# A change to a kernel

A Trainium2 kernel in Tile for eight cores. Each change is traced through the code before it is run; then its result is given, and at the end why.

## The inputs

From the reference program:

~~~python
kernel_name = 'mk_decoder_postln_d1_seqx_r8_5964ca'
~~~

The reference program's inputs, by name, type and shape, before any split over the cores:

~~~text
x: bfloat16 [4, 256, 512]
ctx_4096: bfloat16 [4, 1601, 512]
L0_attn_Wq: bfloat16 [512, 16, 32]
L0_attn_bq: bfloat16 [16, 32]
L0_attn_Wk: bfloat16 [512, 16, 8]
L0_attn_bk: bfloat16 [16, 8]
L0_attn_Wv: bfloat16 [512, 16, 8]
L0_attn_bv: bfloat16 [16, 8]
L0_xattn_Wq: bfloat16 [512, 4096]
L0_xattn_Wk: bfloat16 [512, 1024]
L0_xattn_Wv: bfloat16 [512, 1024]
L0_xattn_Wo: bfloat16 [4096, 512]
L0_xattn_q_norm_w: bfloat16 [128]
L0_xattn_k_norm_w: bfloat16 [128]
L0_ffn_router_weight: bfloat16 [64, 512]
L0_ffn_router_bias: bfloat16 [64]
L0_ffn_expert_bias: bfloat16 [64, 512]
~~~

## The kernel

This version passes the check below. Parts that the changes do not touch are left out, as marked.

~~~python
import concourse.bass as bass
import concourse.tile as tile
from concourse import mybir
from concourse.masks import make_identity
F32 = mybir.dt.float32
BF = mybir.dt.bfloat16
ALU = mybir.AluOpType
ACTF = mybir.ActivationFunctionType
AX = mybir.AxisListType
B, S, E = 4, 256, 512
NCTX = 1601
NKV = NCTX + S
HD = 128
NH = 4
G = 4
KT_START = [i * 128 for i in range(13)] + [NCTX, NCTX + 128]
KT_SIZE = [128] * 12 + [65, 128, 128]
NKT = 15
LN_EPS = 1e-5
RMS_EPS = 1e-6
def input_shard_spec():
    bat = ("core_a", "core_b")
    return {
        "x": (bat, "hbm", None),
        "ctx_4096": (bat, None, None),
        "L0_xattn_Wq": (None, "hbm"),
        "L0_xattn_Wk": (None, "hbm"),
        "L0_xattn_Wv": (None, "hbm"),
        "L0_xattn_Wo": ("hbm", None),
    }
def kernel(tc, ins, outs):
# ... lines 32 to 37 left out
    with es:
        cst = es.enter_context(tc.sbuf_pool(name="cst", bufs=1))
        big = es.enter_context(tc.sbuf_pool(name="big", bufs=1))
        wk = es.enter_context(tc.sbuf_pool(name="wk", bufs=2))
        pp = es.enter_context(tc.sbuf_pool(name="pp", bufs=6))
        ps = es.enter_context(tc.psum_pool(name="ps", bufs=1))
        def psS():
            return ps.tile([128, 2, 512], F32, name="psS", tag="S", bufs=2)
        def psO(t, dt=F32):
            return ps.tile([128, 512], dt, name=f"psO{t}", tag=f"O{t}", bufs=1)
        def psM(shape, dt=F32):
            return ps.tile(shape, dt, name="psM", tag="M", bufs=2)
        nc.scalar.preload_act_table_set("natural_log_exp_and_others")
        ident = cst.tile([128, 128], BF, name="ident")
        make_identity(nc, ident[:])
        ones_m = cst.tile([128, 128], BF, name="ones_m")
        nc.gpsimd.memset(ones_m[:], 1.0 / 128.0)
        ones_1 = cst.tile([128, 128], BF, name="ones_1")
        nc.gpsimd.memset(ones_1[:], 1.0)
        onec = cst.tile([128, 1], BF, name="onec")
# ... lines 58 to 60 left out
        x_nat = big.tile([128, E], BF, name="x_nat")
        swq = big.tile([128, 4, 16, 32], BF, name="swq")
        swk = big.tile([128, 4, 16, 8], BF, name="swk")
        swv = big.tile([128, 4, 16, 8], BF, name="swv")
        wk_sb = big.tile([128, 4, 512], BF, name="wk_sb")
        wv_sb = big.tile([128, 4, 512], BF, name="wv_sb")
        kvT = [big.tile([128, 4, 512], BF, name=f"kvT{g}") for g in range(3)]
        ctx12 = big.tile([128, E], BF, name="ctx12")
        def load_T(g):
            for c in range(4):
                nc.sync.dma_start(out=kvT[g][:, c, :], in_=ctx_d[g * 512:(g + 1) * 512, c * 128:(c + 1) * 128], transpose=True)
        ctx0 = big.tile([128, 4, E], BF, name="ctx0")
        for i in range(2):
            nc.sync.dma_start(out=ctx0[:, 2 * i:2 * i + 2, :], in_=ctx_d[i * 256:i * 256 + 256, :].rearrange("(t p) e -> p t e", p=128))
        for hp in range(2):
# ... lines 76 to 83 left out
        bq_bc = cst.tile([128, 128, 4], BF, name="bq_bc")
        nc.gpsimd.dma_start(out=bq_bc[:], in_=ins["L0_attn_bq"][:].rearrange("d (h g) -> (d h) g", g=4).partition_broadcast(128))
        bk_bc = cst.tile([128, 128], BF, name="bk_bc")
        nc.gpsimd.dma_start(out=bk_bc[:], in_=ins["L0_attn_bk"][:].rearrange("d h -> (d h)").partition_broadcast(128))
        bv_bc = cst.tile([128, 16, 8], BF, name="bv_bc")
# ... lines 89 to 91 left out
        qnw = cst.tile([128, 2], BF, name="qnw")
        nc.gpsimd.dma_start(out=qnw[:, 0:1], in_=ins["L0_xattn_q_norm_w"][:].rearrange("(p o) -> p o", o=1))
        nc.gpsimd.dma_start(out=qnw[:, 1:2], in_=ins["L0_xattn_k_norm_w"][:].rearrange("(p o) -> p o", o=1))
        rb_bc = cst.tile([128, 64], BF, name="rb_bc")
        nc.gpsimd.dma_start(out=rb_bc[:], in_=ins["L0_ffn_router_bias"][:].partition_broadcast(128))
        rw_nat = cst.tile([64, 512], BF, name="rw_nat")
        nc.gpsimd.dma_start(out=rw_nat[:], in_=ins["L0_ffn_router_weight"][:])
        eb_sb = cst.tile([64, 512], BF, name="eb_sb")
        nc.gpsimd.dma_start(out=eb_sb[:], in_=ins["L0_ffn_expert_bias"][:])
        wq_sb = big.tile([128, 4, 2048], BF, name="wq_sb")
# ... lines 102 to 104 left out
        wo_sb = big.tile([128, 16, 512], BF, name="wo_sb")
# ... lines 106 to 108 left out
        nw = cst.tile([128, 1], F32, name="nw")
        nc.vector.tensor_tensor(out=nw[:], in0=qnw[:, 0:1], in1=qnw[:, 1:2], op=ALU.mult)
        epsc = {}
        for nm_, v_ in (("ln", LN_EPS), ("rms", RMS_EPS), ("rms128", 128 * RMS_EPS)):
            e_ = cst.tile([128, 1], F32, name="eps_" + nm_)
            nc.gpsimd.memset(e_[:], v_)
            epsc[nm_] = e_
        def rsqrt(o, i, eps, p=128, scale=1.0):
            nc.scalar.activation(o, i, ACTF.Ln, bias=epsc[eps][:p], scale=scale)
            nc.scalar.activation(o, o, ACTF.Exp, scale=-0.5)
        def layernorm(dst, src, p):
            st = wk.tile([128, 6], F32, name="ln_st")
            nc.vector.bn_stats(st[:p], src)
            mv = wk.tile([128, 2], F32, name="ln_mv")
            nc.vector.bn_aggr(mv[:p], st[:p])
            rs = wk.tile([128, 1], F32, name="ln_rs")
            rsqrt(rs[:p], mv[:p, 1:2], "ln", p)
            for d in dst:
                nc.vector.tensor_scalar(out=d, in0=src, scalar1=mv[:p, 0:1], scalar2=rs[:p], op0=ALU.subtract, op1=ALU.mult)
        qkvb = cst.tile([128, 384], F32, name="qkvb")
        x1 = big.tile([128, E], F32, name="x1")
        kv12 = big.tile([128, 4, 65], BF, name="kv12")
        xl = [big.tile([128, 4, 128], BF, name=f"xl{t}") for t in range(2)]
        kT = big.tile([128, NH, NKV], BF, name="kT")
        v_sb = big.tile([128, NKT, 512], BF, name="v_sb")
        rk = big.tile([128, NH, NKT], F32, name="rk")
        kss = big.tile([128, NKT, NH], F32, name="kss")
        nc.vector.memset(kss[:, 12, :], 1.0)
        def selfattn(st_ev):
            pq = psO(0)
            for c in range(4):
                lhs = xT[:, c, :]
                for g in range(4):
                    nc.tensor.matmul(pq[:, 0:128], lhsT=lhs, rhs=swq[:, c, :, :].rearrange("p d (h g) -> p d h g", g=4)[:, :, :, g],
                                     start=(c == 0 and g == 0), stop=(c == 3 and g == 3))
            for c in range(4):
                lhs = xT[:, c, :]
                nc.tensor.matmul(pq[:, 128:256], lhsT=lhs, rhs=swk[:, c], start=(c == 0), stop=(c == 3))
            for c in range(4):
                lhs = xT[:, c, :]
                nc.tensor.matmul(pq[:, 256:384], lhsT=lhs, rhs=swv[:, c].rearrange("p e h -> p h e"), start=(c == 0), stop=(c == 3))
            with tc.issue_after(st_ev.ins):
                nc.vector.tensor_reduce(qkvb[:, 0:128], bq_bc[:], axis=AX.X, op=ALU.add)
                nc.vector.tensor_copy(qkvb[:, 128:256], bk_bc[:])
                nc.vector.tensor_copy(qkvb[:, 256:384].rearrange("p (h e) -> p e h", h=8), bv_bc[:])
            qkv = wk.tile([128, 384], BF, name="qkv")
            nc.vector.tensor_tensor(out=qkv[:], in0=pq[:, 0:384], in1=qkvb[:], op=ALU.add)
            q3 = qkv[:, 0:128].rearrange("p (d h) -> p d h", h=8)
            k3 = qkv[:, 128:256].rearrange("p (d h) -> p d h", h=8)
            v3 = qkv[:, 256:384].rearrange("p (h e) -> p h e", e=16)
            pr = wk.tile([128, 16, 16, 8], BF, name="pr", bufs=1)
            nc.vector.tensor_tensor(out=pr[:], in0=q3.unsqueeze(2).to_broadcast([128, 16, 16, 8]),
                                    in1=k3.unsqueeze(1).to_broadcast([128, 16, 16, 8]), op=ALU.mult)
            sc = wk.tile([128, 16, 16], F32, name="sc")
            nc.vector.tensor_reduce(sc[:].rearrange("p d e -> p (d e)"), pr[:].rearrange("p d e h -> p (d e) h"), axis=AX.X, op=ALU.add)
            mx = wk.tile([128, 16], F32, name="mx")
            nc.vector.tensor_reduce(mx[:], sc[:], axis=AX.X, op=ALU.max)
            nc.vector.tensor_tensor(out=sc[:], in0=sc[:], in1=mx[:].unsqueeze(2).to_broadcast([128, 16, 16]), op=ALU.subtract)
            at = wk.tile([128, 16, 16], BF, name="at")
            nc.scalar.activation(at[:], sc[:], ACTF.Exp, scale=0.25)
            sm = wk.tile([128, 16], F32, name="sm")
            nc.vector.tensor_reduce(sm[:], at[:], axis=AX.X, op=ALU.add)
            nc.vector.reciprocal(sm[:], sm[:])
            pr2 = wk.tile([128, 16, 8, 16], BF, name="pr", bufs=1)
            nc.vector.tensor_tensor(out=pr2[:], in0=at[:].unsqueeze(2).to_broadcast([128, 16, 8, 16]),
                                    in1=v3.unsqueeze(1).to_broadcast([128, 16, 8, 16]), op=ALU.mult)
            o = wk.tile([128, 16, 8], F32, name="o")
            nc.vector.tensor_reduce(o[:].rearrange("p d h -> p (d h)"), pr2[:].rearrange("p d h e -> p (d h) e"), axis=AX.X, op=ALU.add)
            nc.vector.tensor_tensor(out=o[:], in0=o[:], in1=sm[:].unsqueeze(2).to_broadcast([128, 16, 8]), op=ALU.mult)
            y = wk.tile([128, E], F32, name="y")
            nc.vector.tensor_tensor(out=y[:].rearrange("p (a g) -> p a g", g=4), in0=x_nat[:].rearrange("p (a g) -> p a g", g=4),
                                    in1=o[:].rearrange("p d h -> p (d h)").unsqueeze(2).to_broadcast([128, 128, 4]), op=ALU.add)
            layernorm([x1b[:], x1[:]], y[:], 128)
        x1b = big.tile([128, E], BF, name="x1b")
        def x1_transposes():
            pt = psM([128, 4, 128], BF)
            for c in range(4):
                nc.tensor.transpose(pt[:, c, :], x1b[:, c * 128:(c + 1) * 128], ident[:])
            nc.scalar.copy(xl[1][:], pt[:])
            pair_send(0, xl[0], xl[1][:])
        rwT = cst.tile([128, 4, 64], BF, name="rwT")
        def kv_src(kt):
            if kt < 12:
                return lambda c: kvT[kt // 4][:, c, (kt % 4) * 128:(kt % 4 + 1) * 128]
            if kt == 12:
                return lambda c: kv12[:, c, :]
            return lambda c: xl[14 - kt][:, c, :]
        def ctx12_T():
            pt = psM([128, 4, 128], BF)
            for c in range(4):
                nc.tensor.transpose(pt[:, c, :65], ctx12[:65, c * 128:(c + 1) * 128], ident[:65, :65])
            nc.scalar.copy(kv12[:], pt[:, :, :65])
        k2s = {}
        def k_proj(kts, g=None):
            lo = KT_START[kts[0]]
            n = sum(KT_SIZE[kt] for kt in kts)
            for hp in range(2):
                pk = psS()
                for j in range(2):
                    h = 2 * hp + j
                    srcs = [(0, n, lambda c: kvT[g][:, c, :])] if g is not None else \
                        [(KT_START[kt] - lo, KT_SIZE[kt], kv_src(kt)) for kt in kts]
                    for o0, sz, f in srcs:
                        for c in range(4):
                            nc.tensor.matmul(pk[:, j, o0:o0 + sz], lhsT=wk_sb[:, c, h * 128:(h + 1) * 128], rhs=f(c), start=(c == 0), stop=(c == 3))
                nc.scalar.copy(kT[:, 2 * hp:2 * hp + 2, lo:lo + n], pk[:, :, :n])
                k2 = pp.tile([128, 2, 512], BF, name="k2", bufs=4)
                nc.gpsimd.tensor_tensor(out=k2[:, :, :n], in0=kT[:, 2 * hp:2 * hp + 2, lo:lo + n], in1=kT[:, 2 * hp:2 * hp + 2, lo:lo + n], op=ALU.mult)
                k2s[kts[0], hp] = k2
        def k_ss(kts):
            lo = KT_START[kts[0]]
            pss = psM([128, 4, NH])
            for j, kt in enumerate(kts):
                o0 = KT_START[kt] - lo
                sz = KT_SIZE[kt]
                for h in range(NH):
                    nc.tensor.matmul(pss[:sz, j, h:h + 1], lhsT=k2s[kts[0], h // 2][:, h % 2, o0:o0 + sz], rhs=onec[:], start=True, stop=True)
            js = list(range(len(kts)))
            if KT_SIZE[kts[0]] < 128:
                nc.vector.tensor_copy(kss[:65, kts[0], :], pss[:65, 0, :])
                js = js[1:]
            nc.vector.tensor_copy(kss[:, kts[js[0]]:kts[js[-1]] + 1, :], pss[:, js[0]:js[-1] + 1, :])
        def v_proj(kts):
            pv = psS()
            for j, kt in enumerate(kts):
                sz = KT_SIZE[kt]
                f = kv_src(kt)
                for c in range(4):
                    nc.tensor.matmul(pv[:sz, j, :], lhsT=f(c), rhs=wv_sb[:, c, :], start=(c == 0), stop=(c == 3))
            sz = KT_SIZE[kts[0]]
            nc.scalar.copy(v_sb[:sz, kts[0]:kts[0] + len(kts), :], pv[:sz, 0:len(kts), :])
        def rk_calc(lo, hi):
            rsqrt(rk[:, :, lo:hi].rearrange("p h k -> p k h"), kss[:, lo:hi, :], "rms128")
        def pair_send(si, dst, src):
            for arm in tc.SwitchCoreId([mybir.EngineType.Pool]):
                peer = arm.logical ^ 1
                ph = logical_to_physical_core_id(peer % TRN2_NUM_CORES_PER_NODE, arm.node_id_4, trn_type="TRN2")
                pa = PhysicalAddress.from_phys(ph)
                mask = get_dma_mask_from_physical(arm.pa.phys, ph)
                cc.remote_dma(dst[:], src, remote_sem=cc.sems[si], pid=pa.pnc, routing_id=arm.pa.rid, dma_engine_mask=mask)
            cc.wait_inc(cc.sems[si], 16, acquire=[dst[:]])
        xT = big.tile([128, 4, 128], BF, name="xT")
        warm = psO(1)
        for _ in range(20):
            nc.tensor.matmul(warm[:, 0:128], lhsT=ones_1[:], rhs=ones_1[:], start=True, stop=True)
        for i in range(4):
            if i % 2 == 0:
                pt = psM([128, 4, 128], BF)[:]
            else:
                pt = psO(i // 2, BF)[:].rearrange("p (c n) -> p c n", c=4)
            for c in range(4):
                nc.tensor.transpose(pt[:, c, :], ctx0[:, i, c * 128:(c + 1) * 128], ident[:])
            st_ev = (nc.scalar.copy, nc.vector.tensor_copy)[i % 2](kvT[0][:, :, i * 128:(i + 1) * 128], pt)
        k_proj([0, 1, 2, 3], 0)
        pt = psM([128, 4, 128], BF)
        for c in range(4):
            nc.tensor.transpose(pt[:, c, :], x_nat[:, c * 128:(c + 1) * 128], ident[:])
        nc.vector.tensor_copy(xT[:], pt[:])
        v_proj([0, 1])
        selfattn(st_ev)
        v_proj([2, 3])
        ctx12_T()
        k_proj([4, 5, 6, 7], 1)
        k_ss([0, 1, 2, 3])
        v_proj([4, 5])
        v_proj([6, 7])
        gath = big.tile([128, 8, E], BF, name="gath")
        nc.gpsimd.memset(gath[:], 0.0)
        x3 = gath[:, 0, :]
        send = big.tile([128, E], BF, name="send")
        recv = big.tile([128, E], BF, name="recv")
        fl_all = big.tile([128, 8, 16], F32, name="fl_all")
        cc_stack = ExitStack()
        cc = cc_stack.enter_context(tc.collective(replica_groups=[list(range(8))], sems=4,
                                                  shared_outs=[xl[0][:], recv[:], gath[:, 1:8, :], fl_all[:]]))
# ... lines 284 to 288 left out
        qT = big.tile([128, NH, 2, 512], BF, name="qT")
        q_st = {}
        def q_part(h, t, g):
# ... lines 292 to 297 left out
            if g == 3:
                qn = pp.tile([128, 512], BF, name="qn", bufs=5)
                nc.vector.tensor_copy(qn[:], pq[:].rearrange("p g n -> p (g n)"))
                q2 = pp.tile([128, 512], BF, name="q2", bufs=4)
                nc.vector.tensor_tensor(out=q2[:], in0=qn[:], in1=qn[:], op=ALU.mult)
                q_st[h, t] = (qn, q2)
        def q_proj(h, t):
            for g in range(4):
                q_part(h, t, g)
        def q_norm(h, t, late=False):
            qn, q2 = q_st[h, t]
            pn = psM([128, 512]) if late else psO(t)
            nc.tensor.matmul(pn[:], lhsT=ones_m[:], rhs=q2[:], start=True, stop=True)
            rq = pp.tile([128, 512], F32, name="rq", tag="rr", bufs=3)
            rsqrt(rq[:], pn[:], "rms")
            nc.vector.scalar_tensor_tensor(out=qT[:, h, t, :], in0=qn[:], scalar=nw[:, 0:1], in1=rq[:], op0=ALU.mult, op1=ALU.mult)
        pt = psM([128, 4, 64], BF)
        for c in range(4):
            nc.tensor.transpose(pt[:, c, :], rw_nat[:, c * 128:(c + 1) * 128], ident[:64, :64])
        nc.vector.tensor_copy(rwT[:], pt[:])
        q_proj(0, 1)
        q_proj(1, 1)
        k_proj([12, 13])
        q_norm(0, 1)
        q_proj(2, 1)
        v_proj([12])
        v_proj([13])
        q_norm(1, 1)
        q_proj(3, 1)
        k_ss([8, 9, 10, 11])
        rk_calc(0, 12)
        q_norm(2, 1)
        q_proj(0, 0)
        q_norm(3, 1)
        k_proj([14])
        k_ss([12, 13])
        q_proj(1, 0)
        q_norm(0, 0)
        v_proj([14])
        q_proj(2, 0)
        q_norm(1, 0)
        k_ss([14])
        rk_calc(12, 15)
        q_proj(3, 0)
        pn_ = psM([128, 64])
        for c in range(4):
            nc.tensor.matmul(pn_[:], lhsT=ones_1[:], rhs=rwT[:, c, :], start=(c == 0), stop=(c == 3))
        nsrw = cst.tile([128, 64], F32, name="nsrw")
        nc.vector.tensor_scalar(out=nsrw[:], in0=pn_[:], scalar1=-1.0, scalar2=None, op0=ALU.mult)
        wacc = big.tile([128, 2, E], F32, name="wacc")
        passes = [(0, (0, 1)), (1, (0, 1)), (2, (0, 1)), (3, (0,)), (3, (1,))]
        items = [(p, kt) for p in range(len(passes)) for kt in range(NKT)]
        st_ = {}
        def emit_S(i):
            p, kt = items[i]
            h, ts = passes[p]
            sz, st = KT_SIZE[kt], KT_START[kt]
            s_ps = psS()
            for j, t in enumerate(ts):
                nc.tensor.matmul(s_ps[:sz, j, :], lhsT=kT[:, h, st:st + sz], rhs=qT[:, h, t, :], start=True, stop=True)
            pt_ = pp.tile([128, 2, 512], BF, name="p", bufs=4)
            n = len(ts)
            nc.scalar.activation(pt_[:sz, :n, :], s_ps[:sz, :n, :], ACTF.Exp, scale=rk[:sz, h, kt:kt + 1])
            st_[i] = pt_
            if kt == 1:
                acc = pp.tile([128, 2, 512], BF, name="acc", bufs=2)
                st_["acc", p] = acc
                nc.vector.tensor_tensor(out=acc[:, :n], in0=st_[i - 1][:, :n], in1=pt_[:, :n], op=ALU.add)
            elif kt > 1 and i != len(items) - 1:
                acc = st_["acc", p]
                nc.vector.tensor_tensor(out=acc[:sz, :n], in0=acc[:sz, :n], in1=pt_[:sz, :n], op=ALU.add)
        def emit_PV(i):
            p, kt = items[i]
            h, ts = passes[p]
            sz = KT_SIZE[kt]
            if kt == 0:
                for t in ts:
                    st_["O", p, t] = psO(t)
            for j, t in enumerate(ts):
                nc.tensor.matmul(st_["O", p, t][:], lhsT=v_sb[:sz, kt, h * 128:(h + 1) * 128], rhs=st_[i][:sz, j, :], start=(kt == 0), stop=(kt == NKT - 1))
        def evac_O(p):
            for t in passes[p][1]:
                oU = pp.tile([128, 512], BF, name="oU", bufs=2)
                nc.vector.tensor_copy(oU[:], st_["O", p, t][:])
                st_["oU", p, t] = oU
        def sums(p):
            for j, t in enumerate(passes[p][1]):
                pz = psM([128, 4])
                for g in range(4):
                    nc.tensor.matmul(pz[:, g:g + 1], lhsT=st_["acc", p][:, j, g * 128:(g + 1) * 128], rhs=onec[:], start=True, stop=True)
                nc.vector.reciprocal(rsum[:, h_of(p, t)], pz[:])
                dg = pp.tile([128, 4, 128], BF, name="dg", bufs=2)
                nc.gpsimd.tensor_tensor(out=dg[:], in0=ident[:].unsqueeze(1).to_broadcast([128, 4, 128]),
                                        in1=rsum[:, h_of(p, t)].unsqueeze(2).to_broadcast([128, 4, 128]), op=ALU.mult)
                st_["dg", p, t] = dg
        def norm(p):
            for j, t in enumerate(passes[p][1]):
                pb = psM([128, 512])
                nc.tensor.matmul(pb[:], lhsT=ones_1[:], rhs=st_["dg", p, t][:].rearrange("p g n -> p (g n)"), start=True, stop=True)
                oT = pp.tile([128, 512], BF, name="oT", bufs=3)
                nc.vector.tensor_tensor(out=oT[:], in0=st_["oU", p, t][:], in1=pb[:], op=ALU.mult)
                st_["oT", p, t] = oT
        rsum = big.tile([128, 8, 4], F32, name="rsum")
        def h_of(p, t):
            return passes[p][0] * 2 + t
        def final_norm(p, t):
            pz = psM([128, 512])
            nc.tensor.matmul(pz[:], lhsT=ones_1[:], rhs=st_["acc", p][:, 0, :], start=True, stop=False)
            nc.tensor.matmul(pz[:], lhsT=ones_1[:], rhs=st_[len(items) - 1][:, 0, :], start=False, stop=True)
            rz = pp.tile([128, 512], F32, name="rz", tag="rr", bufs=3)
            oT = pp.tile([128, 512], BF, name="oT", bufs=3)
            for k in range(2):
                nc.scalar.activation(rz[:, k * 256:k * 256 + 256], pz[:, k * 256:k * 256 + 256], ACTF.Ln)
            for k in range(2):
                nc.scalar.activation(rz[:, k * 256:k * 256 + 256], rz[:, k * 256:k * 256 + 256], ACTF.Exp, scale=-1.0)
            for k in range(2):
                nc.vector.tensor_tensor(out=oT[:, k * 256:k * 256 + 256], in0=st_["O", p, t][:, k * 256:k * 256 + 256], in1=rz[:, k * 256:k * 256 + 256], op=ALU.mult)
            st_["oT", p, t] = oT
        def wo(p, t):
            h, ts = passes[p]
            pw = psM([128, E])
            for g in range(4):
                nc.tensor.matmul(pw[:], lhsT=st_["oT", p, t][:, g * 128:(g + 1) * 128], rhs=wo_sb[:, h * 4 + g, :], start=(g == 0), stop=(g == 3))
            if h == 0:
                if t == 1:
                    nc.vector.tensor_tensor(out=wacc[:, t, :], in0=pw[:], in1=x1[:], op=ALU.add)
                else:
                    nc.vector.tensor_copy(wacc[:, t, :], pw[:])
            elif h < NH - 1:
                nc.vector.tensor_tensor(out=wacc[:, t, :], in0=pw[:], in1=wacc[:, t, :], op=ALU.add)
            return pw
        def tail(pw, x3):
            yb = wk.tile([128, 2, 256], BF, name="yb", bufs=1)
            st = wk.tile([128, 2, 6], F32, name="st2")
            nc.vector.bn_stats(st[:, 0, :], pw[0][:, 0:256])
            nc.scalar.copy(yb[:, 0, :], pw[0][:, 0:256])
            nc.scalar.copy(yb[:, 1, :], pw[1][:, 0:256])
            nc.vector.bn_stats(st[:, 1, :], pw[1][:, 0:256])
            mv = wk.tile([128, 2], F32, name="ln_mv")
            nc.vector.bn_aggr(mv[:], st[:])
            pt = psM([128, 4, 128], BF)
            for c in range(4):
                nc.tensor.transpose(pt[:, c, :], yb[:, c // 2, (c % 2) * 128:(c % 2) * 128 + 128], ident[:])
            yT = wk.tile([128, 4, 128], BF, name="yT", bufs=1)
            nc.vector.tensor_copy(yT[:], pt[:])
            rs = wk.tile([128, 1], F32, name="ln_rs")
# ... lines 444 to 447 left out
            lg = wk.tile([128, 64], F32, name="lg")
            nc.vector.scalar_tensor_tensor(out=lg[:], in0=nsrw[:], scalar=mv[:, 0:1], in1=pl[:, 0:64], op0=ALU.mult, op1=ALU.add)
            nc.vector.scalar_tensor_tensor(out=lg[:], in0=lg[:], scalar=rs[:], in1=rb_bc[:], op0=ALU.mult, op1=ALU.add)
            t8 = wk.tile([128, 8], F32, name="t8")
            nc.vector.max(t8[:], lg[:])
            nm = wk.tile([128, 1], F32, name="nm")
            nc.vector.tensor_scalar(out=nm[:], in0=t8[:, 0:1], scalar1=-1.0, scalar2=None, op0=ALU.mult)
            lr = wk.tile([128, 64], F32, name="lr")
            nc.vector.match_replace(lr[:], t8[:], lg[:], -3.3e38)
            ea = wk.tile([128, 64], F32, name="ea")
            z = wk.tile([128, 1], F32, name="z")
            nc.scalar.activation(ea[:], lg[:], ACTF.Exp, bias=nm[:], accum_out=z[:])
            w = wk.tile([128, 64], BF, name="w")
            ws = wk.tile([128, 1], F32, name="ws")
            nc.vector.scalar_tensor_tensor(out=w[:], in0=lr[:], scalar=-3e38, in1=ea[:], op0=ALU.is_le, op1=ALU.mult, accum_out=ws[:])
            d = wk.tile([128, 1], F32, name="d")
            nc.vector.tensor_scalar(out=d[:], in0=ws[:], scalar1=z[:], scalar2=rs[:], op0=ALU.add, op1=ALU.mult)
            dm = wk.tile([128, 128], BF, name="dm")
# ... lines 466 to 468 left out
            wT = wk.tile([64, 128], BF, name="wT")
            nc.vector.tensor_copy(wT[:], pwt[:])
            rz = wk.tile([128, 1], F32, name="rz1")
            nc.vector.reciprocal(rz[:], z[:])
            rz2 = wk.tile([128, 1], F32, name="rz2")
            nc.vector.tensor_scalar(out=rz2[:], in0=rz[:], scalar1=rz[:], scalar2=None, op0=ALU.mult)
            lrz = wk.tile([128, 1], F32, name="lrz")
            nc.scalar.activation(lrz[:], rz[:], ACTF.Ln)
            pb = (psS(), psS())
            for k in range(2):
                nc.tensor.matmul(pb[k][:, 0, 0:256], lhsT=dm[:], rhs=yb[:, k, :], start=True, stop=False)
            for k in range(2):
                nc.tensor.matmul(pb[k][:, 0, 0:256], lhsT=wT[:], rhs=eb_sb[:, k * 256:k * 256 + 256], start=False, stop=True)
            st3 = wk.tile([128, 2, 6], F32, name="st2")
            for k in range(2):
                nc.vector.bn_stats(st3[:, k, :], pb[k][:, 0, 0:256])
            mv3 = wk.tile([128, 2], F32, name="ln_mv")
            nc.vector.bn_aggr(mv3[:], st3[:])
            rs3 = wk.tile([128, 1], F32, name="ln_rs")
            nc.scalar.activation(rs3[:], mv3[:, 1:2], ACTF.Ln, bias=epsc["ln"][:], scale=rz2[:])
            nc.scalar.activation(rs3[:], rs3[:], ACTF.Exp, scale=-0.5, bias=lrz[:])
            nb = wk.tile([128, 1], F32, name="nb")
            nc.vector.tensor_scalar(out=nb[:], in0=mv3[:, 0:1], scalar1=rs3[:], scalar2=-1.0, op0=ALU.mult, op1=ALU.mult)
            nc.vector.tensor_scalar(out=x3[:, 0:256], in0=pb[0][:, 0, 0:256], scalar1=mv3[:, 0:1], scalar2=rs3[:], op0=ALU.subtract, op1=ALU.mult)
            nc.scalar.activation(x3[:, 256:512], pb[1][:, 0, 0:256], ACTF.Identity, scale=rs3[:], bias=nb[:])
        def true_max_path():
            mt = big.tile([128, 512], F32, name="mt")
            mb = big.tile([128, 512], F32, name="mb")
            acc = big.tile([128, 512], BF, name="facc")
            for h in range(NH):
                for t in range(2):
                    def scores(kt):
                        sz, st = KT_SIZE[kt], KT_START[kt]
                        s_ps = psS()
                        nc.tensor.matmul(s_ps[:sz, 0, :], lhsT=kT[:, h, st:st + sz], rhs=qT[:, h, t, :], start=True, stop=True)
                        return s_ps, sz
# ... lines 505 to 508 left out
                    mtb = wk.tile([128, 512], BF, name="yb", bufs=1)
# ... lines 510 to 513 left out
                    mq = wk.tile([128, 4], F32, name="mq")
                    nc.vector.tensor_reduce(mq[:], pt[:], axis=AX.X, op=ALU.max)
                    dg = pp.tile([128, 4, 128], BF, name="dg", bufs=2)
# ... lines 517 to 522 left out
                    for kt in range(NKT):
                        s_ps, sz = scores(kt)
                        d_ = pp.tile([128, 512], F32, name="rz", tag="rr", bufs=3)
                        nc.vector.scalar_tensor_tensor(out=d_[:sz], in0=s_ps[:sz, 0, :], scalar=rk[:sz, h, kt:kt + 1], in1=mb[:sz], op0=ALU.mult, op1=ALU.subtract)
                        p_ = pp.tile([128, 2, 512], BF, name="p", bufs=4)
# ... lines 528 to 535 left out
                    rz = pp.tile([128, 512], F32, name="rz", tag="rr", bufs=3)
                    nc.vector.reciprocal(rz[:], pz[:])
                    oT = pp.tile([128, 512], BF, name="oT", bufs=3)
# ... lines 539 to 548 left out
            with tc.collective(replica_groups=[list(range(8))], sems=2, shared_outs=[wq_sb[:]]) as c2:
                inc = c2.remote_dma_broadcast_einops(ex[0], send[:], remote_sem=c2.sems[0], repeat="R p f -> S p R f")
                c2.wait_inc(c2.sems[0], inc, acquire=[ex[0]])
                pid = nc.vector.partition_id()
                bt = nc.vector.snap(pid // 2)
# ... lines 554 to 556 left out
                for k in range(2):
                    y_ = big.tile([128, 256], F32, name=f"fy{k}")
# ... lines 559 to 561 left out
                inc = c2.remote_dma_broadcast_einops(ex[1], send[:], remote_sem=c2.sems[1], repeat="R p f -> S p R f")
                c2.wait_inc(c2.sems[1], inc, acquire=[ex[1]])
            store(ex[1])
        def gather_root():
            for arm in tc.SwitchCoreId([mybir.EngineType.Pool]):
                rank = arm.logical % 8
                if rank == 0:
                    total = 0
                    for r in range(1, 8):
                        src = logical_to_physical_core_id((arm.logical + r) % TRN2_NUM_CORES_PER_NODE, arm.node_id_4, trn_type="TRN2")
                        total += bin(get_dma_mask_from_physical(src, arm.pa.phys)).count("1")
                    cc.wait_inc(cc.sems[2], total, acquire=[gath[:, 1:8, :]])
                else:
                    root = arm.logical - rank
# ... lines 576 to 581 left out
        def store(g_):
            ov = out[:].rearrange("b (u p) e -> p (b u) e", u=2)
            nc.sync.dma_start(out=ov[:, 0:4], in_=g_[:, 0:4, :])
            nc.scalar.dma_start(out=ov[:, 4:8], in_=g_[:, 4:8, :])
        def send_partner(pw):
            nc.vector.tensor_tensor(out=send[:], in0=pw[:], in1=wacc[:, 0, :], op=ALU.add)
            pair_send(1, recv, send[:])
            nc.gpsimd.tensor_tensor(out=wacc[:, 1, :], in0=wacc[:, 1, :], in1=recv[:], op=ALU.add)
            hi = big.tile([128, E], BF, name="wr_hi")
            lo = big.tile([128, E], BF, name="wr_lo")
            nc.gpsimd.tensor_copy(hi[:], wacc[:, 1, :])
            nc.gpsimd.tensor_tensor(out=lo[:], in0=wacc[:, 1, :], in1=hi[:], op=ALU.subtract)
            st_["wr"] = (hi, lo)
        def final_wo():
            pw = (psO(0), psM([128, 512]))
            for k in range(2):
                for j in range(2):
                    nc.tensor.matmul(pw[k][:, 0:256], lhsT=ident[:], rhs=st_["wr"][j][:, k * 256:k * 256 + 256], start=(j == 0), stop=False)
            st_["pw"] = pw
        hooks = {}
        def hook(p, kt, f):
            hooks.setdefault((p, kt), []).append(f)
        hook(0, 8, lambda: q_norm(2, 0, True))
        hook(1, 9, lambda: q_norm(3, 0, True))
        for p_ in range(4):
            hook(p_ + 1, 3 if p_ < 2 else 4, lambda p_=p_: norm(p_))
            for t_ in passes[p_][1]:
                if p_ < 3:
                    hook(p_ + 1, (5 if p_ < 2 else 6) + 2 * t_, lambda p_=p_, t_=t_: wo(p_, t_))
        hook(4, 5, lambda: send_partner(wo(3, 0)))
        emit_S(0)
        emit_S(1)
        for i in range(len(items)):
            p, kt = items[i]
            if i + 2 < len(items):
                emit_S(i + 2)
            if kt == 0 and p > 0:
                evac_O(p - 1)
                sums(p - 1)
            emit_PV(i)
            for f in hooks.get(items[i], []):
                f()
        final_wo()
        final_norm(4, 1)
        warm = psS()
        for _ in range(6):
            nc.tensor.matmul(warm[:, 0, :], lhsT=ones_1[:], rhs=wo_sb[:, 0, :], start=True, stop=True)
        pw = st_["pw"]
        for k in range(2):
            for g in range(4):
                nc.tensor.matmul(pw[k][:, 0:256], lhsT=st_["oT", 4, 1][:, g * 128:(g + 1) * 128],
                                 rhs=wo_sb[:, 12 + g, k * 256:k * 256 + 256], start=False, stop=(g == 3))
        pz2 = psM([128, 4])
        for g in range(4):
            nc.tensor.matmul(pz2[:, g:g + 1], lhsT=st_["acc", 4][:, 0, g * 128:(g + 1) * 128], rhs=onec[:], start=True, stop=False)
            nc.tensor.matmul(pz2[:, g:g + 1], lhsT=st_[len(items) - 1][:, 0, g * 128:(g + 1) * 128], rhs=onec[:], start=False, stop=True)
        nc.vector.reciprocal(rsum[:, h_of(4, 1)], pz2[:])
        lim = big.tile([128, 4], F32, name="lim")
        nc.vector.tensor_reduce(lim[:, 0:1], rsum[:].rearrange("p a b -> p (a b)"), axis=AX.X, op=ALU.max)
        nc.vector.tensor_reduce(lim[:, 1:2], rsum[:].rearrange("p a b -> p (a b)"), axis=AX.X, op=ALU.min)
        nc.vector.tensor_scalar(out=lim[:, 2:3], in0=lim[:, 0:1], scalar1=1e25, scalar2=None, op0=ALU.is_gt)
        flb = big.tile([128, 1], BF, name="flb")
        nc.vector.scalar_tensor_tensor(out=flb[:], in0=lim[:, 1:2], scalar=1e-30, in1=lim[:, 2:3], op0=ALU.is_lt, op1=ALU.max)
        pf = psM([128, 1])
        nc.tensor.matmul(pf[:], lhsT=ones_1[:], rhs=flb[:], start=True, stop=True)
        fl = big.tile([128, 16], F32, name="fl")
        nc.vector.tensor_copy(fl[:], pf[:].to_broadcast([128, 16]))
        inc = cc.remote_dma_broadcast_einops(fl_all[:], fl[:], remote_sem=cc.sems[3], repeat="R p f -> S p R f")
        cc.wait_inc(cc.sems[3], inc, acquire=[fl_all[:]])
        tail(pw, x3)
        flt = big.tile([1, 1], F32, name="flt")
        nc.vector.tensor_reduce(flt[:], fl_all[0:1].rearrange("p r f -> p (r f)"), axis=AX.X, op=ALU.add)
        fli = big.tile([1, 1], mybir.dt.int32, name="fli")
        nc.vector.tensor_copy(fli[:], flt[:])
        gather_root()
        bad = nc.values_load(fli[0:1, 0:1], min_val=0, max_val=1 << 20)
        with tc.If(bad > 0):
            true_max_path()
~~~

## The check

Each version is built for the chip and then run in the instruction-level simulator with its race detector on. The run must end, and the outputs must be finite and agree with the reference within bounds. A version can fail by a data race, a semaphore race, a deadlock, NaN or inf, wrong values, a read of memory that it has not written, or a refusal by the build. The simulator fills memory that was never written with NaN and refuses most reads of bytes that still belong to an earlier tile. Tile gives a tile its slot at its first write; tiles of one tag take their slots in the order in which the code first writes them, while other ready work may be reordered; a deadlock over slots is found when the kernel is built.

## Change 1, to the kernel above

~~~diff
--- before.py
+++ after.py
@@ -134,23 +134,24 @@
         rk = big.tile([128, NH, NKT], F32, name="rk")
         kss = big.tile([128, NKT, NH], F32, name="kss")
         nc.vector.memset(kss[:, 12, :], 1.0)
+        swqs = big.tile([128, 4, 128], BF, name="swqs")
         def selfattn(st_ev):
-            pq = psO(0)
-            for c in range(4):
-                lhs = xT[:, c, :]
-                for g in range(4):
-                    nc.tensor.matmul(pq[:, 0:128], lhsT=lhs, rhs=swq[:, c, :, :].rearrange("p d (h g) -> p d h g", g=4)[:, :, :, g],
-                                     start=(c == 0 and g == 0), stop=(c == 3 and g == 3))
-            for c in range(4):
-                lhs = xT[:, c, :]
-                nc.tensor.matmul(pq[:, 128:256], lhsT=lhs, rhs=swk[:, c], start=(c == 0), stop=(c == 3))
-            for c in range(4):
-                lhs = xT[:, c, :]
-                nc.tensor.matmul(pq[:, 256:384], lhsT=lhs, rhs=swv[:, c].rearrange("p e h -> p h e"), start=(c == 0), stop=(c == 3))
             with tc.issue_after(st_ev.ins):
+                with nc.allow_low_precision("summed weights round to bf16 like the weights themselves"):
+                    nc.vector.tensor_reduce(swqs[:].rearrange("p c a -> p (c a)"), swq[:].rearrange("p c d (h g) -> p (c d h) g", g=4), axis=AX.X, op=ALU.add)
                 nc.vector.tensor_reduce(qkvb[:, 0:128], bq_bc[:], axis=AX.X, op=ALU.add)
                 nc.vector.tensor_copy(qkvb[:, 128:256], bk_bc[:])
                 nc.vector.tensor_copy(qkvb[:, 256:384].rearrange("p (h e) -> p e h", h=8), bv_bc[:])
+            pq = psO(0)
+            for c in range(4):
+                lhs = xT[:, c, :]
+                nc.tensor.matmul(pq[:, 0:128], lhsT=lhs, rhs=swqs[:, c, :], start=(c == 0), stop=(c == 3))
+            for c in range(4):
+                lhs = xT[:, c, :]
+                nc.tensor.matmul(pq[:, 128:256], lhsT=lhs, rhs=swk[:, c], start=(c == 0), stop=(c == 3))
+            for c in range(4):
+                lhs = xT[:, c, :]
+                nc.tensor.matmul(pq[:, 256:384], lhsT=lhs, rhs=swv[:, c].rearrange("p e h -> p h e"), start=(c == 0), stop=(c == 3))
             qkv = wk.tile([128, 384], BF, name="qkv")
             nc.vector.tensor_tensor(out=qkv[:], in0=pq[:, 0:384], in1=qkvb[:], op=ALU.add)
             q3 = qkv[:, 0:128].rearrange("p (d h) -> p d h", h=8)
@@ -211,13 +212,15 @@
                     for o0, sz, f in srcs:
                         for c in range(4):
                             nc.tensor.matmul(pk[:, j, o0:o0 + sz], lhsT=wk_sb[:, c, h * 128:(h + 1) * 128], rhs=f(c), start=(c == 0), stop=(c == 3))
-                nc.scalar.copy(kT[:, 2 * hp:2 * hp + 2, lo:lo + n], pk[:, :, :n])
-                k2 = pp.tile([128, 2, 512], BF, name="k2", bufs=4)
-                nc.gpsimd.tensor_tensor(out=k2[:, :, :n], in0=kT[:, 2 * hp:2 * hp + 2, lo:lo + n], in1=kT[:, 2 * hp:2 * hp + 2, lo:lo + n], op=ALU.mult)
-                k2s[kts[0], hp] = k2
-        def k_ss(kts):
+                k_out(pk, hp, lo, n, kts[0])
+        def k_out(pk, hp, lo, n, kt0):
+            nc.scalar.copy(kT[:, 2 * hp:2 * hp + 2, lo:lo + n], pk[:, :, :n])
+            k2 = pp.tile([128, 2, 512], BF, name="k2", bufs=4)
+            nc.gpsimd.tensor_tensor(out=k2[:, :, :n], in0=kT[:, 2 * hp:2 * hp + 2, lo:lo + n], in1=kT[:, 2 * hp:2 * hp + 2, lo:lo + n], op=ALU.mult)
+            k2s[kt0, hp] = k2
+        def k_ss(kts, late=False):
             lo = KT_START[kts[0]]
-            pss = psM([128, 4, NH])
+            pss = psO(1)[:, 0:16].rearrange("p (a b) -> p a b", a=4) if late else psM([128, 4, NH])[:]
             for j, kt in enumerate(kts):
                 o0 = KT_START[kt] - lo
                 sz = KT_SIZE[kt]
@@ -259,14 +262,21 @@
             for c in range(4):
                 nc.tensor.transpose(pt[:, c, :], ctx0[:, i, c * 128:(c + 1) * 128], ident[:])
             st_ev = (nc.scalar.copy, nc.vector.tensor_copy)[i % 2](kvT[0][:, :, i * 128:(i + 1) * 128], pt)
-        k_proj([0, 1, 2, 3], 0)
+        pks = (psS(), psS())
+        for half in range(2):
+            for h in range(NH):
+                for c in range(4):
+                    nc.tensor.matmul(pks[h // 2][:, h % 2, half * 256:half * 256 + 256], lhsT=wk_sb[:, c, h * 128:(h + 1) * 128],
+                                     rhs=kvT[0][:, c, half * 256:half * 256 + 256], start=(c == 0), stop=(c == 3))
+        for hp in range(2):
+            k_out(pks[hp], hp, 0, 512, 0)
         pt = psM([128, 4, 128], BF)
         for c in range(4):
             nc.tensor.transpose(pt[:, c, :], x_nat[:, c * 128:(c + 1) * 128], ident[:])
         nc.vector.tensor_copy(xT[:], pt[:])
         v_proj([0, 1])
+        v_proj([2, 3])
         selfattn(st_ev)
-        v_proj([2, 3])
         ctx12_T()
         k_proj([4, 5, 6, 7], 1)
         k_ss([0, 1, 2, 3])
@@ -320,61 +330,88 @@
         k_proj([12, 13])
         q_norm(0, 1)
         q_proj(2, 1)
+        q_norm(1, 1)
+        q_proj(3, 1)
         v_proj([12])
         v_proj([13])
-        q_norm(1, 1)
-        q_proj(3, 1)
+        q_norm(2, 1)
         k_ss([8, 9, 10, 11])
         rk_calc(0, 12)
-        q_norm(2, 1)
         q_proj(0, 0)
         q_norm(3, 1)
-        k_proj([14])
-        k_ss([12, 13])
         q_proj(1, 0)
         q_norm(0, 0)
-        v_proj([14])
         q_proj(2, 0)
         q_norm(1, 0)
-        k_ss([14])
-        rk_calc(12, 15)
-        q_proj(3, 0)
-        pn_ = psM([128, 64])
+        k_proj([14])
+        k_ss([12, 13], True)
+        v_proj([14])
+        q_norm(2, 0)
+        pn_ = psO(1)
         for c in range(4):
-            nc.tensor.matmul(pn_[:], lhsT=ones_1[:], rhs=rwT[:, c, :], start=(c == 0), stop=(c == 3))
+            nc.tensor.matmul(pn_[:, 0:64], lhsT=ones_1[:], rhs=rwT[:, c, :], start=(c == 0), stop=(c == 3))
         nsrw = cst.tile([128, 64], F32, name="nsrw")
-        nc.vector.tensor_scalar(out=nsrw[:], in0=pn_[:], scalar1=-1.0, scalar2=None, op0=ALU.mult)
+        nc.vector.tensor_scalar(out=nsrw[:], in0=pn_[:, 0:64], scalar1=-1.0, scalar2=None, op0=ALU.mult)
         wacc = big.tile([128, 2, E], F32, name="wacc")
         passes = [(0, (0, 1)), (1, (0, 1)), (2, (0, 1)), (3, (0,)), (3, (1,))]
-        items = [(p, kt) for p in range(len(passes)) for kt in range(NKT)]
+        pairs = [(0, 1), (2, 3), (4, 5), (6, 7), (8, 9), (10, 11), (13, 14), (12,)]
+        items = [(p, i) for p in range(len(passes)) for i in range(NKT if p < 3 else len(pairs))]
         st_ = {}
-        def emit_S(i):
-            p, kt = items[i]
-            h, ts = passes[p]
-            sz, st = KT_SIZE[kt], KT_START[kt]
+        def slots(p, i):
+            if p < 3:
+                return [(i, 0), (i, 1)]
+            return [(kt, passes[p][1][0]) for kt in pairs[i]]
+        def emit_S(n):
+            p, i = items[n]
+            h = passes[p][0]
             s_ps = psS()
-            for j, t in enumerate(ts):
+            pt_ = pp.tile([128, 2, 512], BF, name="p", bufs=4)
+            sl = slots(p, i)
+            for j, (kt, t) in enumerate(sl):
+                sz, st = KT_SIZE[kt], KT_START[kt]
                 nc.tensor.matmul(s_ps[:sz, j, :], lhsT=kT[:, h, st:st + sz], rhs=qT[:, h, t, :], start=True, stop=True)
-            pt_ = pp.tile([128, 2, 512], BF, name="p", bufs=4)
-            n = len(ts)
-            nc.scalar.activation(pt_[:sz, :n, :], s_ps[:sz, :n, :], ACTF.Exp, scale=rk[:sz, h, kt:kt + 1])
-            st_[i] = pt_
-            if kt == 1:
+            if p < 3:
+                nc.scalar.activation(pt_[:sz], s_ps[:sz], ACTF.Exp, scale=rk[:sz, h, kt:kt + 1])
+            else:
+                for j, (kt, t) in enumerate(sl):
+                    sz = KT_SIZE[kt]
+                    nc.scalar.activation(pt_[:sz, j, :], s_ps[:sz, j, :], ACTF.Exp, scale=rk[:sz, h, kt:kt + 1])
+            st_[p, i] = pt_
+            if i == 1:
                 acc = pp.tile([128, 2, 512], BF, name="acc", bufs=2)
                 st_["acc", p] = acc
-                nc.vector.tensor_tensor(out=acc[:, :n], in0=st_[i - 1][:, :n], in1=pt_[:, :n], op=ALU.add)
-            elif kt > 1 and i != len(items) - 1:
+                nc.vector.tensor_tensor(out=acc[:], in0=st_[p, 0][:], in1=pt_[:], op=ALU.add)
+            elif 1 < i < (NKT, NKT, NKT, 7, 6)[p]:
                 acc = st_["acc", p]
-                nc.vector.tensor_tensor(out=acc[:sz, :n], in0=acc[:sz, :n], in1=pt_[:sz, :n], op=ALU.add)
-        def emit_PV(i):
-            p, kt = items[i]
-            h, ts = passes[p]
-            sz = KT_SIZE[kt]
-            if kt == 0:
-                for t in ts:
+                nc.vector.tensor_tensor(out=acc[:sz], in0=acc[:sz], in1=pt_[:sz], op=ALU.add)
+        def emit_PV(n):
+            p, i = items[n]
+            h = passes[p][0]
+            last = i == (NKT if p < 3 else len(pairs)) - 1
+            if i == 0:
+                for t in passes[p][1]:
                     st_["O", p, t] = psO(t)
-            for j, t in enumerate(ts):
-                nc.tensor.matmul(st_["O", p, t][:], lhsT=v_sb[:sz, kt, h * 128:(h + 1) * 128], rhs=st_[i][:sz, j, :], start=(kt == 0), stop=(kt == NKT - 1))
+            sl = slots(p, i)
+            for j, (kt, t) in enumerate(sl):
+                sz = KT_SIZE[kt]
+                first = i == 0 and (p < 3 or j == 0)
+                nc.tensor.matmul(st_["O", p, t][:], lhsT=v_sb[:sz, kt, h * 128:(h + 1) * 128], rhs=st_[p, i][:sz, j, :],
+                                 start=first, stop=last and (p < 3 or j == len(sl) - 1))
+        def sum_src(p, t):
+            a = st_["acc", p]
+            if p < 3:
+                return [a[:, t, :]]
+            src = [a[:, 0, :], a[:, 1, :]]
+            if p == 4:
+                src += [st_[p, 6][:, 0, :], st_[p, 6][:, 1, :]]
+            return src + [st_[p, 7][:KT_SIZE[12], 0, :]]
+        def col_sums(p, t):
+            pz = psM([128, 4])
+            src = sum_src(p, t)
+            for g in range(4):
+                for k, a in enumerate(src):
+                    nc.tensor.matmul(pz[:, g:g + 1], lhsT=a[:, g * 128:(g + 1) * 128], rhs=onec[:a.shape[0]], start=(k == 0), stop=(k == len(src) - 1))
+            nc.vector.reciprocal(rsum[:, h_of(p, t)], pz[:])
         def evac_O(p):
             for t in passes[p][1]:
                 oU = pp.tile([128, 512], BF, name="oU", bufs=2)
@@ -382,10 +419,7 @@
                 st_["oU", p, t] = oU
         def sums(p):
             for j, t in enumerate(passes[p][1]):
-                pz = psM([128, 4])
-                for g in range(4):
-                    nc.tensor.matmul(pz[:, g:g + 1], lhsT=st_["acc", p][:, j, g * 128:(g + 1) * 128], rhs=onec[:], start=True, stop=True)
-                nc.vector.reciprocal(rsum[:, h_of(p, t)], pz[:])
+                col_sums(p, t)
                 dg = pp.tile([128, 4, 128], BF, name="dg", bufs=2)
                 nc.gpsimd.tensor_tensor(out=dg[:], in0=ident[:].unsqueeze(1).to_broadcast([128, 4, 128]),
                                         in1=rsum[:, h_of(p, t)].unsqueeze(2).to_broadcast([128, 4, 128]), op=ALU.mult)
@@ -400,10 +434,14 @@
         rsum = big.tile([128, 8, 4], F32, name="rsum")
         def h_of(p, t):
             return passes[p][0] * 2 + t
+        def final_sums():
+            pz = psM([128, 512])
+            src = sum_src(4, 1)
+            for k, a in enumerate(src):
+                nc.tensor.matmul(pz[:], lhsT=ones_1[:a.shape[0]], rhs=a, start=(k == 0), stop=(k == len(src) - 1))
+            st_["pz"] = pz
         def final_norm(p, t):
-            pz = psM([128, 512])
-            nc.tensor.matmul(pz[:], lhsT=ones_1[:], rhs=st_["acc", p][:, 0, :], start=True, stop=False)
-            nc.tensor.matmul(pz[:], lhsT=ones_1[:], rhs=st_[len(items) - 1][:, 0, :], start=False, stop=True)
+            pz = st_["pz"]
             rz = pp.tile([128, 512], F32, name="rz", tag="rr", bufs=3)
             oT = pp.tile([128, 512], BF, name="oT", bufs=3)
             for k in range(2):
@@ -426,7 +464,7 @@
             elif h < NH - 1:
                 nc.vector.tensor_tensor(out=wacc[:, t, :], in0=pw[:], in1=wacc[:, t, :], op=ALU.add)
             return pw
-        def tail(pw, x3):
+        def tail(pw, x3, mid=None):
             yb = wk.tile([128, 2, 256], BF, name="yb", bufs=1)
             st = wk.tile([128, 2, 6], F32, name="st2")
             nc.vector.bn_stats(st[:, 0, :], pw[0][:, 0:256])
@@ -479,6 +517,8 @@
                 nc.tensor.matmul(pb[k][:, 0, 0:256], lhsT=dm[:], rhs=yb[:, k, :], start=True, stop=False)
             for k in range(2):
                 nc.tensor.matmul(pb[k][:, 0, 0:256], lhsT=wT[:], rhs=eb_sb[:, k * 256:k * 256 + 256], start=False, stop=True)
+            if mid:
+                mid()
             st3 = wk.tile([128, 2, 6], F32, name="st2")
             for k in range(2):
                 nc.vector.bn_stats(st3[:, k, :], pb[k][:, 0, 0:256])
@@ -586,69 +626,75 @@
         def send_partner(pw):
             nc.vector.tensor_tensor(out=send[:], in0=pw[:], in1=wacc[:, 0, :], op=ALU.add)
             pair_send(1, recv, send[:])
-            nc.gpsimd.tensor_tensor(out=wacc[:, 1, :], in0=wacc[:, 1, :], in1=recv[:], op=ALU.add)
+        def split_own():
             hi = big.tile([128, E], BF, name="wr_hi")
             lo = big.tile([128, E], BF, name="wr_lo")
             nc.gpsimd.tensor_copy(hi[:], wacc[:, 1, :])
             nc.gpsimd.tensor_tensor(out=lo[:], in0=wacc[:, 1, :], in1=hi[:], op=ALU.subtract)
-            st_["wr"] = (hi, lo)
+            st_["wr"] = (hi, lo, recv)
         def final_wo():
             pw = (psO(0), psM([128, 512]))
             for k in range(2):
-                for j in range(2):
+                for j in range(3):
                     nc.tensor.matmul(pw[k][:, 0:256], lhsT=ident[:], rhs=st_["wr"][j][:, k * 256:k * 256 + 256], start=(j == 0), stop=False)
             st_["pw"] = pw
         hooks = {}
         def hook(p, kt, f):
             hooks.setdefault((p, kt), []).append(f)
-        hook(0, 8, lambda: q_norm(2, 0, True))
-        hook(1, 9, lambda: q_norm(3, 0, True))
+        def pre(p, f):
+            hooks.setdefault(("pre", p), []).append(f)
+        hook(0, 0, lambda: q_norm(3, 0, True))
         for p_ in range(4):
-            hook(p_ + 1, 3 if p_ < 2 else 4, lambda p_=p_: norm(p_))
-            for t_ in passes[p_][1]:
-                if p_ < 3:
-                    hook(p_ + 1, (5 if p_ < 2 else 6) + 2 * t_, lambda p_=p_, t_=t_: wo(p_, t_))
-        hook(4, 5, lambda: send_partner(wo(3, 0)))
+            hook(p_ + 1, (3, 3, 2, 2)[p_], lambda p_=p_: norm(p_))
+            if p_ < 3:
+                hook(p_ + 1, (5, 5, 4)[p_], lambda p_=p_: wo(p_, 0))
+                pre(p_ + 2, lambda p_=p_: wo(p_, 1))
+        hook(4, 0, split_own)
+        hook(4, 3, lambda: send_partner(wo(3, 0)))
         emit_S(0)
         emit_S(1)
-        for i in range(len(items)):
-            p, kt = items[i]
-            if i + 2 < len(items):
-                emit_S(i + 2)
-            if kt == 0 and p > 0:
+        q_proj(3, 0)
+        k_ss([14], True)
+        rk_calc(12, 15)
+        for n in range(len(items)):
+            p, i = items[n]
+            if n + 2 < len(items):
+                emit_S(n + 2)
+            if i == 0 and p > 0:
                 evac_O(p - 1)
                 sums(p - 1)
-            emit_PV(i)
-            for f in hooks.get(items[i], []):
+                for f in hooks.get(("pre", p), []):
+                    f()
+            if n == len(items) - 2:
+                final_sums()
+            emit_PV(n)
+            for f in hooks.get(items[n], []):
                 f()
         final_wo()
         final_norm(4, 1)
         warm = psS()
-        for _ in range(6):
+        for _ in range(3):
             nc.tensor.matmul(warm[:, 0, :], lhsT=ones_1[:], rhs=wo_sb[:, 0, :], start=True, stop=True)
         pw = st_["pw"]
         for k in range(2):
             for g in range(4):
                 nc.tensor.matmul(pw[k][:, 0:256], lhsT=st_["oT", 4, 1][:, g * 128:(g + 1) * 128],
                                  rhs=wo_sb[:, 12 + g, k * 256:k * 256 + 256], start=False, stop=(g == 3))
-        pz2 = psM([128, 4])
-        for g in range(4):
-            nc.tensor.matmul(pz2[:, g:g + 1], lhsT=st_["acc", 4][:, 0, g * 128:(g + 1) * 128], rhs=onec[:], start=True, stop=False)
-            nc.tensor.matmul(pz2[:, g:g + 1], lhsT=st_[len(items) - 1][:, 0, g * 128:(g + 1) * 128], rhs=onec[:], start=False, stop=True)
-        nc.vector.reciprocal(rsum[:, h_of(4, 1)], pz2[:])
-        lim = big.tile([128, 4], F32, name="lim")
-        nc.vector.tensor_reduce(lim[:, 0:1], rsum[:].rearrange("p a b -> p (a b)"), axis=AX.X, op=ALU.max)
-        nc.vector.tensor_reduce(lim[:, 1:2], rsum[:].rearrange("p a b -> p (a b)"), axis=AX.X, op=ALU.min)
-        nc.vector.tensor_scalar(out=lim[:, 2:3], in0=lim[:, 0:1], scalar1=1e25, scalar2=None, op0=ALU.is_gt)
-        flb = big.tile([128, 1], BF, name="flb")
-        nc.vector.scalar_tensor_tensor(out=flb[:], in0=lim[:, 1:2], scalar=1e-30, in1=lim[:, 2:3], op0=ALU.is_lt, op1=ALU.max)
-        pf = psM([128, 1])
-        nc.tensor.matmul(pf[:], lhsT=ones_1[:], rhs=flb[:], start=True, stop=True)
-        fl = big.tile([128, 16], F32, name="fl")
-        nc.vector.tensor_copy(fl[:], pf[:].to_broadcast([128, 16]))
-        inc = cc.remote_dma_broadcast_einops(fl_all[:], fl[:], remote_sem=cc.sems[3], repeat="R p f -> S p R f")
-        cc.wait_inc(cc.sems[3], inc, acquire=[fl_all[:]])
-        tail(pw, x3)
+        def check_sums():
+            col_sums(4, 1)
+            lim = big.tile([128, 4], F32, name="lim")
+            nc.vector.tensor_reduce(lim[:, 0:1], rsum[:].rearrange("p a b -> p (a b)"), axis=AX.X, op=ALU.max)
+            nc.vector.tensor_reduce(lim[:, 1:2], rsum[:].rearrange("p a b -> p (a b)"), axis=AX.X, op=ALU.min)
+            nc.vector.tensor_scalar(out=lim[:, 2:3], in0=lim[:, 0:1], scalar1=1e25, scalar2=None, op0=ALU.is_gt)
+            flb = big.tile([128, 1], BF, name="flb")
+            nc.vector.scalar_tensor_tensor(out=flb[:], in0=lim[:, 1:2], scalar=1e-30, in1=lim[:, 2:3], op0=ALU.is_lt, op1=ALU.max)
+            pf = psM([128, 1])
+            nc.tensor.matmul(pf[:], lhsT=ones_1[:], rhs=flb[:], start=True, stop=True)
+            fl = big.tile([128, 16], F32, name="fl")
+            nc.vector.tensor_copy(fl[:], pf[:].to_broadcast([128, 16]))
+            inc = cc.remote_dma_broadcast_einops(fl_all[:], fl[:], remote_sem=cc.sems[3], repeat="R p f -> S p R f")
+            cc.wait_inc(cc.sems[3], inc, acquire=[fl_all[:]])
+        tail(pw, x3, check_sums)
         flt = big.tile([1, 1], F32, name="flt")
         nc.vector.tensor_reduce(flt[:], fl_all[0:1].rearrange("p r f -> p (r f)"), axis=AX.X, op=ALU.add)
         fli = big.tile([1, 1], mybir.dt.int32, name="fli")
~~~

### Trace

1. Hunks in order.
 - selfattn: new `swqs` (big, 1,024 bytes per partition) holds the g-sum of `swq`. 4 matmuls replace 16 into `pq[:, 0:128]`.
 - k_proj: its end becomes `k_out`. k_ss gains `late`, which uses `psO(1)` columns 0:16.
 - First K projection: two `psS` tiles, filled in two halves of 256 columns. `v_proj([2, 3])` moves ahead of selfattn.
 - Projection order changes, and `pn_` moves to tag O1.
 - Passes 3 and 4 take key tiles in `pairs`. New `slots`, `sum_src`, `col_sums`, `final_sums`; tags p, acc, S, O, M.
 - tail gets `mid`. send_partner loses the add of recv, split_own is new, and final_wo runs three matmuls per half.
 - New hook table with `pre`. `q_proj(3, 0)`, `k_ss([14], True)` and `rk_calc(12, 15)` follow `emit_S(1)`. The flag exchange becomes `check_sums`.

2. swqs indices. `"p c d (h g) -> p (c d h) g"` has strides c 512, d 32, h 4. 8·4 = 32 and 16·32 = 512, so the merge is one stride of 4 with count 512. The output is also 512 long. Column a = 8d + h matches the old rhs order "p d h". SBUF to SBUF on VectorE is legal, and the bf16 output stands inside `allow_low_precision`.

3. swqs rounding: can it push the values out of bounds? Each summed weight gets a relative error of at most 2^-9, independent over 512 terms. The result `qkv` is already bf16 with the same relative rounding, so q's error grows by a small factor only. `issue_after(st_ev.ins)` names the VectorE copy of i = 3. The reduce is queued behind that copy and waits for swq's DMA, neither of which depends on selfattn. No cycle.

4. Space, in bytes per partition. Printed big tiles, with the fallback's: about 135,400. pp: 8192+5120+4096+6144+8192+4096+2048+2048+3072 = 43,008. wk about 19,100, cst about 6,800. The sum is about 204,300 before the change and 205,300 after it, plus small padding, against about 208 KiB. The gap stays above 5 KiB. PSUM: S 2×2 banks, O0 and O1, M 2, which is 8 banks, as before.

5. Split K projection. half=0, h=0 writes `pks[0][:, 0, 0:256]` over c = 0..3 and closes. Then come h=1 (second bank of pks[0]) and h=2, 3 (pks[1]). half=1, h=0 starts at columns 256:512 of the first bank. Does that start damage the first half? The Trainium skill, "PSUM", says that first_mm clears the bank's bits and leaves unwritten bytes alone. The first half's group had stopped, so its data stands. `k_out(pks[hp], hp, 0, 512, 0)` then reads all 512 columns, all written. The next psS, in `v_proj([0, 1])`, takes pks[0]'s slot after the scalar copy, which waits for nothing later.

6. k2 tiles (bufs=4). Tiles for 8..11 and 12-13 fill four slots. `k_ss([8, 9, 10, 11])` precedes `k_proj([14])`, which takes the first two. `k_ss([12, 13], True)` and `k_ss([14], True)` read live tiles. Reads of pss: `[:65, 0]`, `[:, 1:2]`, and for 14 `[:, 0:1]`, all just written. The O1 users here are k_ss, pn_ and k_ss([14]), each drained by a VectorE op, all before `emit_PV(0)` first writes psO(1).

7. rk and qT readiness. emit_S(0) and emit_S(1) need rk for kt 0 and 1, from `rk_calc(0, 12)`, and `q_norm(0, 0)` and `q_norm(0, 1)`, all earlier. kt = 12 is first read in emit_S at n = 10, after `rk_calc(12, 15)`. qT for h=3, t=0 comes from the hook at (0, 0), before pass 3. qn and q2 hold at most two live tiles each. The PSUM tag of q_part is on a left-out line; its tile is emptied when g == 3.

8. Item trips. items: 45 for passes 0..2 and 8 each for passes 3 and 4, in all 61. Pass 0, i=12: both slots have sz = 65, and acc[:65] is added. Pass 3, i=0: kt 0 and 1 with t=0, two activations with their own rk column. i=1 writes acc whole; i=2..6 add, with kt 13 and 14 at i=6, both 128 rows. i=7 is kt 12 in slot 0 only and is outside `1 < i < 7`. sum_src(3) adds acc 0, acc 1 and `st_[3, 7][:65, 0]`: 12 + 2 + 1 = 15 tiles. Pass 4: acc covers i = 0..5 (12 tiles), then `st_[4, 6]` twice and `st_[4, 7]`: again 15. The unwritten second half of the i=7 tile is never read.

9. Tag p, bufs=4. Does sums(3) read a tile whose slot a later p tile needs before it? At n = (4, 0) emit_S((4, 2)) comes first. The last four allocations are (3,7), (4,0), (4,1), (4,2), which fit the four slots, so (3,7) can keep its slot until sums(3) has read it. (4,3) replaces it at n = (4, 1), after sums(3). (4,6) and (4,7) are followed by no p tile before the fallback, so check_sums may read them late.

10. PV groups. In pass 3, first is i=0, j=0, and stop is i=7, j=0 since len(sl) = 1. One start and one stop per bank. Pass 3 uses O0 after evac_O(2); pass 4 uses O1, also evacuated there. final_wo's psO(0) comes after evac_O(3).

11. Small operands. For 65-row sources, `onec[:65]` faces lhsT [65,128] and `ones_1[:65]` faces rhs [65,512]; contraction sizes agree. In col_sums each g column runs start to stop before the next g, so no open group is cleared.

12. Hooks. norm(0) at (1,3), wo(0,0) at (1,5), wo(0,1) at pre 2. norm(1) at (2,3), (2,5), pre 3. norm(2) at (3,2), (3,4), pre 4. norm(3) at (4,2), wo(3,0) at (4,3). oT has 3 slots: norm(1)'s second tile reuses oT(0,1)'s slot at the latest, whose reader ran at pre 2. dg and oU have 2 each and are read by norm before the next sums.

13. split_own and recv. The pre 4 hook runs wo(2,1) before `hook(4, 0, split_own)`, so wacc[:, 1] holds x1 and heads 0..2. wo(3,0) is written later and touches wacc[:, 0] only through send. The output sum is hi + lo + recv + head 3 at t=1, the same terms as before. The recv read is now a TensorE rhs after `cc.wait_inc(cc.sems[si], 16, acquire=[dst[:]])`, which the tracker ties to the reader. All operands are bf16. Deadlock with the partner? Own wo(3,0) and send precede the recv matmul on every core, so both sides send before waiting.

14. M slots at the end. final_sums' pz takes one and pw[1] the other. final_norm's two Ln reads free pz, then tail's pt uses that slot. final_norm depends only on pz and O1, not on pt. pw[1] is freed by the copy and bn_stats in tail. pl and pwt allocations are left out; pwt is copied to wT before the mid call. check_sums then uses M for pz and pf while both S slots hold pb, which it does not touch.

15. Flag exchange. Semaphore 3 has one broadcast and one wait per core, now inside tail; gather_root still comes after. All cores run the same order: sems 0, 1, 3, 2. rsum's eight rows are all filled: h_of gives 0..5, 6 and 7. fl_all's reader stands after the acquire. gather_root's and true_max_path's hidden lines are unaltered and give no printed conflict. No wait was removed except that of the Pool add, whose place the matmul's dependence takes.

16. Weighing. No printed fault is found. The riskiest new access is the TensorE read of recv in final_wo, closed by the acquire in pair_send; next is the late read of `st_[4, 6]`, closed by the four p slots. Remaining doubt lies in the left-out allocations and the rounding of swqs. A pass is expected.

Verdict before the run: it passes the check (chance of passing: 86 in 100).

### Result

The version passed the check.

## Why change 1 passed

A near version read memory that it had not written, or went out of bounds:

~~~text
concourse.bass_interp.WorkerFailure: Worker process crashed during simulation: 1 (exit code 1), 2 (exit code 1), 3 (exit code 1), 4 (exit code 1), 5 (exit code 1), 6 (exit code 1), 7 (exit code 1), 8 (exit code 1)
Worker 1 raised RuntimeError: Attempt to read data for sbuf tensor swqs_191 (id: 43) accessed memory that's uninitialized
(The other workers' errors are in this exception's `raised`, and on stderr.)
~~~

From that version to this one:

~~~diff
--- before.py
+++ after.py
@@ -137,14 +137,4 @@
         swqs = big.tile([128, 4, 128], BF, name="swqs")
         def selfattn(st_ev):
-            pq = psO(0)
-            for c in range(4):
-                lhs = xT[:, c, :]
-                nc.tensor.matmul(pq[:, 0:128], lhsT=lhs, rhs=swqs[:, c, :], start=(c == 0), stop=(c == 3))
-            for c in range(4):
-                lhs = xT[:, c, :]
-                nc.tensor.matmul(pq[:, 128:256], lhsT=lhs, rhs=swk[:, c], start=(c == 0), stop=(c == 3))
-            for c in range(4):
-                lhs = xT[:, c, :]
-                nc.tensor.matmul(pq[:, 256:384], lhsT=lhs, rhs=swv[:, c].rearrange("p e h -> p h e"), start=(c == 0), stop=(c == 3))
             with tc.issue_after(st_ev.ins):
                 with nc.allow_low_precision("summed weights round to bf16 like the weights themselves"):
@@ -153,4 +143,14 @@
                 nc.vector.tensor_copy(qkvb[:, 128:256], bk_bc[:])
                 nc.vector.tensor_copy(qkvb[:, 256:384].rearrange("p (h e) -> p e h", h=8), bv_bc[:])
+            pq = psO(0)
+            for c in range(4):
+                lhs = xT[:, c, :]
+                nc.tensor.matmul(pq[:, 0:128], lhsT=lhs, rhs=swqs[:, c, :], start=(c == 0), stop=(c == 3))
+            for c in range(4):
+                lhs = xT[:, c, :]
+                nc.tensor.matmul(pq[:, 128:256], lhsT=lhs, rhs=swk[:, c], start=(c == 0), stop=(c == 3))
+            for c in range(4):
+                lhs = xT[:, c, :]
+                nc.tensor.matmul(pq[:, 256:384], lhsT=lhs, rhs=swv[:, c].rearrange("p e h -> p h e"), start=(c == 0), stop=(c == 3))
             qkv = wk.tile([128, 384], BF, name="qkv")
             nc.vector.tensor_tensor(out=qkv[:], in0=pq[:, 0:384], in1=qkvb[:], op=ALU.add)
~~~

The change could most easily have broken at the new buffer `swqs`. Its only writer is the `nc.vector.tensor_reduce(swqs[:]..., swq[:]...)` in selfattn, and its only reader is the matmul with `rhs=swqs[:, c, :]`. Tile takes dependences from the order in which the code writes the accesses. In the passing version the `with tc.issue_after(st_ev.ins):` block stands before `pq = psO(0)` and the matmuls, so each matmul is a read after a write and waits for VectorE.

The near version has the same lines with the matmuls written first. There the matmul has no earlier writer to wait for, and the reduce becomes a later write that waits for the matmul. Its message fits exactly: "Attempt to read data for sbuf tensor swqs_191 ... accessed memory that's uninitialized". The old kernel could keep its matmuls above the block, because they read `swq`, not a result of the block, and `qkvb` was first read below it.

The rule, that a dependence runs only from an earlier written access, follows from the per-instruction access history of the language and is confirmed by the message. The other moved reads, `recv` after the acquire in `pair_send` and `st_[4, 6]` within four p slots, also hold. What a chip would do is not run.

The trace in hindsight. The forecast was right, but the trace did not state the deciding fact. Step 2 checked the strides, shape and dtype of the `swqs` reduce, and step 3 its rounding and a possible cycle. Neither set the writer's place before the matmul that reads it. Step 16 named the riskiest new access as "the TensorE read of recv in final_wo"; the near run shows that `swqs` was a place where line order alone decides.

Two details of the trace are false, and neither changes the verdict. Step 3 bounds the relative rounding error of a summed weight by 2^-9; bf16 has eight significant bits, so the bound for round-to-nearest is 2^-8. Step 12 gives norm(1)'s second oT tile the slot of oT(0,1). It is the fourth oT tile on three slots, so in rotation it takes the slot of oT(0,0), whose reader ran at (1,5), and oT(0,1)'s slot goes to norm(2)'s first tile, after its reader at pre 2. Recounted: 45 + 16 = 61 items, and 12 + 2 + 1 = 15 key tiles in passes 3 and 4. Step 4's space total partly rests on left-out lines, as do step 7 on q_part and step 14 on tail's allocations. The pass settles the build's space, the slot order and the rounding within the check's bounds.

To carry over. When a change makes a Tile matmul read a buffer that a nearby block computes, check that the block is written above the matmul in the code, since an `issue_after` block below it gives the read no writer to wait for.
